# A change to a kernel

A Trainium2 kernel in Tile for eight cores. Each change is traced through the code before it is run; then its result is given, and at the end why.

## The inputs

From the reference program:

~~~python
kernel_name = 'mk_adj_resnorm_d4_adj_r2_8c1f83'
~~~

The reference program's inputs, by name, type and shape, before any split over the cores:

~~~text
x: bfloat16 [8, 1024, 128]
adj: bfloat16 [8, 1024, 1024]
L0_gnn_Wq: bfloat16 [128, 128]
L0_gnn_bq: bfloat16 [128]
L0_gnn_Wk: bfloat16 [128, 128]
L0_gnn_Wv: bfloat16 [128, 128]
L0_gnn_bv: bfloat16 [128]
L1_gnn_W: bfloat16 [128, 128]
L1_gnn_b: bfloat16 [128]
L2_gnn_W: bfloat16 [128, 128]
L2_gnn_a: bfloat16 [4, 64]
L3_gnn_B: bfloat16 [128, 128]
~~~

## The kernel

This version passes the check below.

~~~python
import concourse.bass as bass
from concourse import libnrt, mybir
from concourse.masks import make_identity
F32 = mybir.dt.float32
BF = mybir.dt.bfloat16
ALU = mybir.AluOpType
AF = mybir.ActivationFunctionType
CORES = ("core_a", "core_b", "hbm")
NB = 8
P = 128
EPS = 1e-5
W_MASK = 131072.0
C_EXP = 10000.0 / 131072.0
QSCALE = (1.0 / 128.0 ** 0.5) / C_EXP
NPIECE = 4
ARRIVALS = 80
NF0 = 30
NF1 = 0
NF2 = 16
NF4 = 20
def input_shard_spec():
    return {"x": (CORES, None, None), "adj": (CORES, None, None)}
def rank0_of(arm):
    chip = arm.pa.phys // 8
    for phys in range(8 * chip, 8 * chip + 8):
        a = libnrt.ArmIdentity(phys + 128 * arm.node_id_4, n=512)
        if a.logical % 8 == 0:
            return a.pa
    raise AssertionError
def kernel(tc, ins, outs):
    nc = tc.nc
    x_d = ins["x"]
    adj_d = ins["adj"]
    ET = mybir.EngineType
    with tc.sbuf_pool(name="big", bufs=1) as sb, \
         tc.sbuf_pool(name="work", bufs=3) as wk, \
         tc.tile_pool(name="dram", bufs=1, space=bass.MemoryType.DRAM) as dr, \
         tc.psum_pool(name="ps", bufs=1) as ps:
        with tc.manual_schedule(engines={ET.PE, ET.Activation, ET.DVE, ET.Pool, ET.SP}):
            emit(tc, nc, ins, outs, x_d, adj_d, sb, wk, dr, ps)
DVE1 = (2, 4, 6)
POOL3 = 7
POOL_M = 6
def plan_l2():
    hop = 0.15
    late = 0.6
    act_q = [("T", 3), ("T", 2), (0, 0), (1, 0), ("T", 1)] + [(ib, 0) for ib in range(2, NB)]
    act_q += [(ib, 1) for ib in range(NB) if ib not in DVE1]
    dve_q, pool_q = [], []
    for ib in range(NB):
        dve_q.append(("max", (ib, 3)))
        dve_q.append(("max", (ib, 2)))
        if ib in DVE1:
            dve_q.append(("max", (ib, 1)))
        if ib in (1, 2):
            pool_q.append(("diag", ib - 1))
        if ib < POOL3:
            pool_q.append(("mulp", (ib, 3)))
        dve_q.append(("mulv", (ib, 2)))
        if ib in DVE1:
            dve_q.append(("mulv", (ib, 1)))
        if ib >= POOL3:
            dve_q.append(("mulv", (ib, 3)))
    cost = {"max": 0.40, "mulv": 0.60, "mulp": 2.07, "mm": 0.62, "act": 1.02, "acc": 0.2, "accq": 0.27}
    free = {"act": 0.0, "dve": 2.8, "pool": 3.2, "pe": 1.8}
    done, events = {}, []
    slots = [0.0, 0.0]
    accs = [("accq", ib) for ib in range(NB)]
    ready = {("accq", ib): 3.0 + 0.3 * ib for ib in range(NB)}
    mm_q = list(act_q)
    n_acc = NB + 4 * NB
    def run_simple(q, eng):
        progress = False
        while q:
            kind, u = q[0]
            if kind == "diag":
                q.pop(0)
                events.append((free[eng], kind, u))
                free[eng] += 1.36
                continue
            dep = ("T", u[1]) if kind == "max" else ("max", u)
            if dep not in done:
                break
            t = max(free[eng], done[dep] + hop)
            q.pop(0)
            free[eng] = t + cost[kind]
            done[(kind if kind == "max" else "mul", u)] = free[eng]
            events.append((t, kind, u))
            if kind != "max":
                accs.append(("acc", u))
                ready[("acc", u)] = free[eng] + late
            progress = True
        return progress
    while n_acc:
        while run_simple(dve_q, "dve") or run_simple(pool_q, "pool"):
            pass
        cand = []
        if mm_q:
            cand.append((max(free["pe"], min(slots)), 0, ("mm", mm_q[0])))
        for k, a in enumerate(accs):
            cand.append((max(free["pe"], ready[a]), 1, a))
        t, _, (kind, u) = min(cand, key=lambda c: (c[0], c[1]))
        free["pe"] = t + cost[kind]
        events.append((t, kind, u))
        if kind == "mm":
            mm_q.pop(0)
            ta = max(free["act"], free["pe"] + hop)
            free["act"] = ta + cost["act"]
            events.append((ta, "act", u))
            slots[slots.index(min(slots))] = free["act"] + hop
            if u[0] == "T":
                done[u] = free["act"]
            else:
                accs.append(("acc", u))
                ready[("acc", u)] = free["act"] + late
        else:
            accs.remove((kind, u))
            n_acc -= 1
    order = [(k, u) for _, k, u in sorted(events, key=lambda e: e[0])]
    tail = [u for k, u in order if k == "acc"][-4:]
    return [(k, u) for k, u in order if not (k == "acc" and u in tail)], tail
def emit(tc, nc, ins, outs, x_d, adj_d, sb, wk, dr, ps):
    V_, S_, G_, PE_ = nc.vector, nc.scalar, nc.gpsimd, nc.tensor
    def st_tile(shape, dt, name):
        return ps.tile(shape, dt, name=name, tag="st", bufs=2)
    def b1_tile(shape, dt, name):
        return ps.tile(shape, dt, name=name, tag="b1", bufs=3)
    def mm(out, lhsT, rhs, start, stop):
        PE_.matmul(out, lhsT=lhsT, rhs=rhs, start=start, stop=stop, skip_group_check=True)
    xT = sb.tile([P, NB, P], BF, name="xT")
    x = sb.tile([P, NB, P], BF, name="x")
    wq = sb.tile([P, P], BF, name="wq")
    wk_ = sb.tile([P, P], BF, name="wk_")
    wv = sb.tile([P, P], BF, name="wv")
    w1 = sb.tile([P, P], BF, name="w1")
    wvT = sb.tile([P, P], BF, name="wvT")
    w1T = sb.tile([P, P], BF, name="w1T")
    w2T = sb.tile([P, P], BF, name="w2T")
    w2 = sb.tile([P, P], BF, name="w2")
    b3 = sb.tile([P, P], BF, name="b3")
    bq = sb.tile([P, 1], BF, name="bq")
    bv = sb.tile([1, P], BF, name="bv")
    b1b = sb.tile([P, P], BF, name="b1b")
    a2 = sb.tile([P, 2], BF, name="a2")
    A = sb.tile([P, NB, 1024], BF, name="A")
    AT = sb.tile([P, NB, 1024], BF, name="AT")
    xv = x_d[0].rearrange("(b p) f -> p b f", p=P)
    av = adj_d[0].rearrange("(b p) m -> p b m", p=P)
    def load_at(lo, hi):
        nc.sync.dma_start_transpose(out=AT[:, :, lo * P:hi * P], in_=adj_d[0, lo * P:hi * P, :])
    S_.dma_start(out=wk_[:], in_=ins["L0_gnn_Wk"][:, :])
    S_.dma_start(out=bq[:], in_=ins["L0_gnn_bq"][:].rearrange("(p o) -> p o", o=1))
    S_.dma_start(out=wv[:], in_=ins["L0_gnn_Wv"][:, :])
    nc.sync.dma_start(out=wq[:], in_=ins["L0_gnn_Wq"][:, :])
    nc.sync.dma_start_transpose(out=xT[:].rearrange("f b p -> f (b p)"), in_=x_d[0])
    load_at(0, 1)
    load_at(1, 2)
    nc.sync.dma_start(out=x[:], in_=xv)
    for b in range(2, NB):
        load_at(b, b + 1)
    for g in range(4):
        nc.sync.dma_start(out=A[:, 2 * g:2 * g + 2, :], in_=av[:, 2 * g:2 * g + 2, :])
    S_.preload_act_table_set("natural_log_exp_and_others")
    idn = sb.tile([P, P], BF, name="idn")
    make_identity(nc, idn[:])
    G_.dma_start(out=bv[:], in_=ins["L0_gnn_bv"][:].rearrange("(o p) -> o p", o=1))
    G_.dma_start(out=b1b[:], in_=ins["L1_gnn_b"][:].rearrange("(o p) -> o p", o=1).to_broadcast([P, P]))
    G_.dma_start(out=w2[:], in_=ins["L2_gnn_W"][:, :])
    G_.dma_start(out=w1[:], in_=ins["L1_gnn_W"][:, :])
    for s in range(2):
        G_.dma_start(out=a2[:, s:s + 1],
                     in_=ins["L2_gnn_a"][:, s * 32:(s + 1) * 32].rearrange("h (d o) -> h d o", o=1))
    G_.dma_start(out=b3[:], in_=ins["L3_gnn_B"][:, :])
    warm = sb.tile([P, P], BF, name="warm")
    V_.memset(warm[:], 0.0)
    misc = ps.tile([P, 512], F32, name="misc", tag="misc", bufs=1)
    def fill(n):
        for _ in range(n):
            mm(misc[:, 384:512], warm[:], warm[:], True, True)
    fill(NF0)
    ones1 = sb.tile([1, P], BF, name="ones1")
    V_.memset(ones1[:], 1.0)
    onec = sb.tile([P, 1], BF, name="onec")
    V_.memset(onec[:], 1.0)
    nbig = sb.tile([P, 1], F32, name="nbig")
    V_.memset(nbig[:], -10000.0)
    epst = sb.tile([P, 1], F32, name="epst")
    V_.memset(epst[:], EPS)
    hsel = sb.tile([P, 4], BF, name="hsel")
    V_.memset(hsel[:], 0.0)
    for h in range(4):
        V_.memset(hsel[32 * h:32 * h + 32, h:h + 1], 1.0)
    V = sb.tile([P, NB, P + 1], BF, name="V")
    V_.memset(V[:, :, P:P + 1], 1.0)
    widn = sb.tile([P, P], BF, name="widn")
    V_.tensor_scalar(out=widn[:], in0=idn[:], scalar1=W_MASK, scalar2=None, op0=ALU.mult)
    idn100 = sb.tile([P, P], BF, name="idn100")
    V_.tensor_scalar(out=idn100[:], in0=idn[:], scalar1=100.0, scalar2=None, op0=ALU.mult)
    g_ps = b1_tile([P, P + 1], F32, "g_ps")
    mm(g_ps[:, 0:P], wq[:], wk_[:], True, False)
    mm(g_ps[:, P:P + 1], wk_[:], bq[:], False, True)
    G = sb.tile([P, P], BF, name="G")
    g0 = sb.tile([P, 1], F32, name="g0")
    g0s = sb.tile([P, 1], F32, name="g0s")
    V_.tensor_copy(out=G[:], in_=g_ps[:, 0:P])
    V_.tensor_copy(out=g0[:], in_=g_ps[:, P:P + 1])
    V_.tensor_scalar(out=g0s[:], in0=g0[:], scalar1=QSCALE, scalar2=None, op0=ALU.mult)
    mm(misc[:, 0:P], wv[:], idn[:], True, True)
    S_.copy(out=wvT[:], in_=misc[:, 0:P])
    U = sb.tile([P, NB, P], BF, name="U")
    u_ps = [b1_tile([P, 4, P], F32, "u_ps") for _ in range(2)]
    for hf in range(2):
        mm(u_ps[hf][:], G[:], xT[:, 4 * hf:4 * hf + 4, :], True, True)
    for lo, hi in ((0, 1), (1, 4)):
        V_.tensor_scalar(out=U[:, lo:hi, :], in0=u_ps[0][:, lo:hi, :], scalar1=g0[:], scalar2=QSCALE, op0=ALU.add, op1=ALU.mult)
    S_.activation(out=U[:, 4:8, :], in_=u_ps[1][:], func=AF.Identity, bias=g0s[:], scale=QSCALE)
    def values(hf):
        v_ps = b1_tile([P, 4, P], F32, "v_ps")
        for k in range(4):
            mm(v_ps[:, k, :], xT[:, 4 * hf + k, :], wvT[:], k == 0, False)
        mm(v_ps[:], ones1[:], bv[:].unsqueeze(1).to_broadcast([1, 4, P]), False, True)
        if hf == 0:
            V_.tensor_copy(out=V[:, 0:4, 0:P], in_=v_ps[:])
        else:
            S_.copy(out=V[:, 4:8, 0:P], in_=v_ps[:])
    abd = sb.tile([P, 8], BF, name="abd")
    a2f = sb.tile([P, 2], F32, name="a2f")
    wa = sb.tile([P, 8], BF, name="wa")
    warep = sb.tile([P, 4, P], BF, name="warep")
    chk = sb.tile([P, NB * 11], F32, name="chk")
    rz0 = chk[:, 0:NB]
    rs = chk[:, NB:2 * NB]
    cnt = chk[:, 2 * NB:3 * NB]
    u = chk[:, 3 * NB:7 * NB].rearrange("p (b h) -> p b h", h=4)
    tj = chk[:, 7 * NB:11 * NB].rearrange("p (b h) -> p b h", h=4)
    def ln_stats(y, mv, b):
        st = wk.tile([P, 6], F32, name="bnst", tag="bnst", bufs=12)
        V_.bn_stats(out=st[:], in_=y)
        V_.bn_aggr(out=mv[:, b, :], in_=st[:])
    def ln_rstd(var, rstd, bias):
        n = rstd.shape[1]
        lnv = wk.tile([P, NB], F32, name="lnv", tag="lnv", bufs=4)
        if bias is not None:
            S_.activation(out=lnv[:, 0:n], in_=var, func=AF.Ln, bias=bias)
        else:
            S_.activation(out=lnv[:, 0:n], in_=var, func=AF.Ln)
        S_.activation(out=rstd, in_=lnv[:, 0:n], func=AF.Exp, scale=-0.5)
    def var_of(mv, lo, hi):
        return mv[:, lo:hi, 1:2].rearrange("p b o -> p (b o)")
    def blk(t, i, j):
        return t[:, i, j * P:(j + 1) * P]
    M = sb.tile([P, NB, 1024], BF, name="M")
    MT = sb.tile([P, NB, 1024], BF, name="MT")
    x1 = sb.tile([P, NB, P], BF, name="x1")
    x1r = sb.tile([P, NB, P], BF, name="x1r")
    mv0 = sb.tile([P, NB, 2], F32, name="mv0")
    rstd0 = sb.tile([P, NB], F32, name="rstd0")
    y0, pT, c0 = [None] * NB, [None] * NB, [None] * NB
    def scores(b):
        s_ps = st_tile([P, NB, P], F32, "s_ps")
        for hf in range(2):
            mm(s_ps[:, 4 * hf:4 * hf + 4, :], widn[:], AT[:, 4 * hf:4 * hf + 4, b * P:(b + 1) * P], True, False)
        for kb in range(NB):
            mm(s_ps[:, kb, :], xT[:, kb, :], U[:, b, :], False, kb % 4 == 3)
        pT[b] = wk.tile([P, NB, P], BF, name="pT", tag="pT")
        S_.activation(out=pT[b][:], in_=s_ps[:], func=AF.Exp, scale=C_EXP, bias=nbig[:])
    def context(b):
        c = c0[b] = b1_tile([P, P + 1], F32, "c_ps")
        for kb in range(NB):
            mm(c[:], pT[b][:, kb, :], V[:, kb, :], kb == 0, kb == NB - 1)
    def post0(b):
        c = c0[b]
        V_.reciprocal(out=rz0[:, b:b + 1], in_=c[:, P:P + 1])
        y0[b] = wk.tile([P, P], F32, name="y0", tag="y0", bufs=4)
        V_.scalar_tensor_tensor(out=y0[b][:], in0=c[:, 0:P], scalar=rz0[:, b:b + 1], in1=x[:, b, :], op0=ALU.mult, op1=ALU.add)
        ln_stats(y0[b][:], mv0, b)
    def rstd_0(b):
        ln_rstd(var_of(mv0, b, b + 1), rstd0[:, b:b + 1], epst[:])
    def apply0(b):
        V_.tensor_scalar(out=x1[:, b, :], in0=y0[b][:], scalar1=mv0[:, b, 0:1], scalar2=rstd0[:, b:b + 1], op0=ALU.subtract, op1=ALU.mult)
    def mask_t(b):
        V_.tensor_scalar(out=MT[:, :, b * P:(b + 1) * P], in0=AT[:, :, b * P:(b + 1) * P], scalar1=1e-8, scalar2=None, op0=ALU.is_gt)
    def mask_n(b):
        (V_ if b >= POOL_M else G_).tensor_scalar(out=M[:, b, :], in0=A[:, b, :], scalar1=1e-8, scalar2=None, op0=ALU.is_gt)
    scores(0)
    values(0)
    values(1)
    scores(1)
    mask_t(0)
    mask_t(1)
    Y = sb.tile([P, NB, P + 1], BF, name="Y")
    V_.memset(Y[:, :, P:P + 1], 1.0)
    x1T = [None] * NB
    tps, yps = [None] * NB, [None] * NB
    def l1_tr(b):
        tps[b] = b1_tile([P, P], BF, "x1T_ps")
        PE_.transpose(tps[b][:], x1[:, b, :], idn[:])
    def l1_evac(b):
        x1T[b] = wk.tile([P, P], BF, name="x1T", tag="x1T", bufs=4)
        V_.tensor_copy(out=x1T[b][:], in_=tps[b][:])
    def l1_mm(b):
        mm(misc[:, (b % 2) * P:(b % 2) * P + P], x1T[b][:], w1T[:], True, True)
    def l1_bias(b):
        V_.tensor_tensor(out=Y[:, b, 0:P], in0=misc[:, (b % 2) * P:(b % 2) * P + P], in1=b1b[:], op=ALU.add)
    for b in range(NB):
        if b >= 3:
            l1_tr(b - 3)
        if b >= 4:
            l1_mm(b - 4)
        context(b)
        if b + 2 < NB:
            scores(b + 2)
        if b == 0:
            mm(misc[:, 0:P], w1[:], idn[:], True, True)
            mm(misc[:, P:2 * P], w2[:], idn[:], True, True)
            V_.tensor_copy(out=a2f[:], in_=a2[:])
            for s in range(2):
                V_.tensor_scalar(out=abd[:, 4 * s:4 * s + 4], in0=hsel[:], scalar1=a2f[:, s:s + 1], scalar2=None, op0=ALU.mult)
        if b == 3:
            V_.tensor_copy(out=wa[:], in_=misc[:, 256:264])
            G_.tensor_copy(out=warep[:], in_=wa[:, 4:8].unsqueeze(2).to_broadcast([P, 4, P]))
            for k in range(POOL_M):
                mask_n(k)
        if b >= 3:
            l1_evac(b - 3)
        if b >= 4:
            l1_bias(b - 4)
        post0(b)
        if b > 0:
            apply0(b - 1)
        rstd_0(b)
        if b == 0:
            S_.copy(out=w1T[:], in_=misc[:, 0:P])
            S_.copy(out=w2T[:], in_=misc[:, P:2 * P])
        if b == 2:
            mm(misc[:, 256:264], w2T[:], abd[:], True, True)
        if b < 3:
            mask_t(b + 2)
    o1 = [st_tile([P, 3, P + 1], F32, "o1"), st_tile([P, 3, P + 1], F32, "o1"), b1_tile([P, 2, P + 1], F32, "o1")]
    G3 = ((0, 3), (3, 6), (6, 8))
    def aggregate(m):
        for nb in range(NB):
            mm(o1[nb // 3][:, nb % 3, :], blk(AT, m, nb), Y[:, m, :], m == 0 and nb % 3 == 0, False)
    for m in range(2):
        aggregate(m)
    l1_tr(NB - 3)
    l1_mm(NB - 4)
    l1_evac(NB - 3)
    l1_bias(NB - 4)
    aggregate(2)
    l1_tr(NB - 2)
    l1_mm(NB - 3)
    l1_evac(NB - 2)
    apply0(NB - 1)
    l1_bias(NB - 3)
    for m in range(3, 5):
        aggregate(m)
    l1_tr(NB - 1)
    l1_mm(NB - 2)
    l1_evac(NB - 1)
    l1_bias(NB - 2)
    aggregate(NB - 3)
    l1_mm(NB - 1)
    l1_bias(NB - 1)
    for b in range(5, NB):
        mask_t(b)
    for m in range(NB - 2, NB):
        aggregate(m)
    rsp1 = sb.tile([P, NB], F32, name="rsp1")
    eps1 = sb.tile([P, NB], F32, name="eps1")
    for g, (lo, hi) in enumerate(G3):
        V_.tensor_copy(out=rs[:, lo:hi].unsqueeze(2), in_=o1[g][:, :, P:P + 1])
    scr = dr.tile([NB * P], F32, name="scr")
    rspi = sb.tile([P, NB], F32, name="rspi")
    nc.sync.dma_start(out=scr[:].rearrange("(b p) -> p b", p=P), in_=rs)
    nc.sync.dma_start(out=rspi[:], in_=scr[:].rearrange("(p b) -> p b", b=NB))
    x2 = sb.tile([P, NB, P], BF, name="x2")
    mv1 = sb.tile([P, NB, 2], F32, name="mv1")
    var1 = sb.tile([P, NB], F32, name="var1")
    rstd1 = sb.tile([P, NB], F32, name="rstd1")
    nmr1 = sb.tile([P, NB], F32, name="nmr1")
    r1 = wk.tile([P, NB, P], BF, name="r1", tag="r1", bufs=1)
    for g, (lo, hi) in enumerate(G3):
        S_.activation(out=r1[:, lo:hi, :], in_=o1[g][:, :, 0:P], func=AF.Relu, scale=99.0)
    def x1_rs(b, eng):
        if eng is S_:
            S_.activation(out=x1r[:, b, :], in_=x1[:, b, :], func=AF.Copy, scale=rs[:, b:b + 1])
        else:
            eng.tensor_scalar(out=x1r[:, b, :], in0=x1[:, b, :], scalar1=rs[:, b:b + 1], scalar2=None, op0=ALU.mult)
    for b in range(6):
        x1_rs(b, V_)
    for b in range(6, NB):
        x1_rs(b, S_)
    V_.scalar_tensor_tensor(out=eps1[:], in0=rs, scalar=EPS * 1e4, in1=rs, op0=ALU.mult, op1=ALU.mult)
    fill(NF1)
    for g, (lo, hi) in enumerate(G3):
        mm(o1[g][:, :, 0:P], idn100[:], x1r[:, lo:hi, :], False, False)
        mm(o1[g][:, :, 0:P], idn[:], r1[:, lo:hi, :], False, True)
    def nmr_1(g):
        sl = slice(*G3[g])
        V_.scalar_tensor_tensor(out=nmr1[:, sl].unsqueeze(2), in0=mv1[:, sl, 0:1], scalar=-1.0, in1=rstd1[:, sl].unsqueeze(2), op0=ALU.mult, op1=ALU.mult)
    def apply1(b, on_act):
        z = o1[b // 3][:, b % 3, 0:P]
        if on_act:
            S_.activation(out=x2[:, b, :], in_=z, func=AF.Identity, scale=rstd1[:, b:b + 1], bias=nmr1[:, b:b + 1])
        else:
            V_.tensor_scalar(out=x2[:, b, :], in0=z, scalar1=mv1[:, b, 0:1], scalar2=rstd1[:, b:b + 1], op0=ALU.subtract, op1=ALU.mult)
    def vars_1(g):
        lo, hi = G3[g]
        for b in range(lo, hi):
            V_.bn_aggr(out=mv1[:, b, :], in_=st1[b][:])
        V_.tensor_tensor(out=var1[:, lo:hi], in0=var_of(mv1, lo, hi), in1=eps1[:, lo:hi], op=ALU.add)
    def rstd_1(g):
        lo, hi = G3[g]
        ln_rstd(var1[:, lo:hi], rstd1[:, lo:hi], None)
    x2T = sb.tile([P, NB, P], BF, name="x2T")
    nq = sb.tile([P, NB, 4], F32, name="nq")
    q = sb.tile([P, NB, 4], F32, name="q")
    Z = sb.tile([P, NB, 4, 33], BF, name="Z")
    ZQ = sb.tile([P, NB, 2, 33], BF, name="ZQ")
    D = sb.tile([P, NB, 2, P], BF, name="D")
    s_all = misc[:, 136:200].rearrange("p (b c) -> p b c", c=8)
    T = sb.tile([P, 3, 1024], BF, name="T")
    whp = [None, None]
    def l2_t(hf):
        sl = slice(4 * hf, 4 * hf + 4)
        t_ps = st_tile([P, 4, P], BF, "x2T_ps")
        for k in range(4):
            PE_.transpose(t_ps[:, k, :], x2[:, 4 * hf + k, :], idn[:])
        if hf == 0:
            S_.copy(out=x2T[:, sl, :], in_=t_ps[:])
        else:
            V_.tensor_copy(out=x2T[:, sl, :], in_=t_ps[:])
    def l2_s():
        for k in range(NB):
            mm(s_all[:, k, :], x2T[:, k, :], wa[:], True, True)
        S_.activation(out=tj, in_=s_all[:, :, 4:8], func=AF.Exp, scale=0.8)
        S_.activation(out=q[:], in_=s_all[:, :, 0:4], func=AF.Exp, scale=-0.8)
        S_.activation(out=u, in_=s_all[:, :, 0:4], func=AF.Exp)
    def l2_wh(hf):
        whp[hf] = b1_tile([P, 4, 4, 32], F32, "wh")
        for k in range(4):
            mm(whp[hf][:, k, :, :], x2T[:, 4 * hf + k, :], w2[:], k == 0, k == 3)
    slots = {}
    def do_mm(u):
        t = slots[u] = st_tile([P, NB, P], F32, "m_ps")
        if u[0] == "T":
            for hf in range(2):
                mm(t[:, 4 * hf:4 * hf + 4, :], warep[:, u[1], :], x2T[:, 4 * hf:4 * hf + 4, :], True, True)
        else:
            ib, h = u
            for jb in range(NB):
                mm(t[:, jb, :], blk(MT, jb, ib), D[:, jb, h, :], jb % 4 == 0, jb % 4 == 3)
    def diag(hf, h):
        for jb in range(4 * hf, 4 * hf + 4):
            if h == 1:
                G_.tensor_scalar(out=D[:, jb, h, :], in0=idn[:], scalar1=tj[:, jb, h:h + 1], scalar2=0.0, op0=ALU.mult, op1=ALU.add)
            else:
                V_.tensor_scalar(out=D[:, jb, h, :], in0=idn[:], scalar1=tj[:, jb, h:h + 1], scalar2=None, op0=ALU.mult)
    def zrow(hf):
        sl = slice(4 * hf, 4 * hf + 4)
        V_.tensor_tensor(out=Z[:, sl, :, 0:32], in0=whp[hf][:], in1=u[:, sl, :].unsqueeze(3).to_broadcast([P, 4, 4, 32]), op=ALU.mult)
        G_.tensor_copy(out=Z[:, sl, :, 32:33], in_=u[:, sl, :].unsqueeze(3))
    def zq(hf):
        sl = slice(4 * hf, 4 * hf + 4)
        G_.tensor_tensor(out=ZQ[:, sl, :, :], in0=Z[:, sl, 0:2, :], in1=q[:, sl, 0:2].unsqueeze(3).to_broadcast([P, 4, 2, 33]), op=ALU.mult)
    st1 = {}
    def bn1(b):
        st1[b] = wk.tile([P, 6], F32, name="bnst", tag="bnst", bufs=12)
        V_.bn_stats(out=st1[b][:], in_=o1[b // 3][:, b % 3, 0:P])
    for b in range(3):
        bn1(b)
    vars_1(0)
    rstd_1(0)
    for b in range(3, 6):
        bn1(b)
    nmr_1(0)
    vars_1(1)
    apply1(0, True)
    rstd_1(1)
    for b in range(6, 8):
        bn1(b)
    vars_1(2)
    apply1(1, True)
    rstd_1(2)
    apply1(2, True)
    apply1(3, False)
    nmr_1(2)
    apply1(4, False)
    apply1(5, False)
    apply1(6, True)
    apply1(7, True)
    fill(NF2)
    l2_t(0)
    l2_t(1)
    l2_s()
    do_mm(("T", 3))
    l2_wh(0)
    l2_wh(1)
    do_mm(("T", 2))
    diag(0, 0)
    diag(1, 0)
    V_.tensor_scalar(out=nq[:], in0=q[:], scalar1=-1.0, scalar2=None, op0=ALU.mult)
    zrow(0)
    zq(0)
    zrow(1)
    zq(1)
    V_.tensor_scalar(out=rsp1[:], in0=rs, scalar1=1.0, scalar2=None, op0=ALU.add)
    for b in range(POOL_M, NB):
        mask_n(b)
    o2 = [b1_tile([P, 3, 4, 33], F32, "o2") for _ in range(3)]
    first = [True] * 3
    def acc2(jb, h0, h1, lhsT, rhs, last):
        g = jb // 3
        mm(o2[g][:, jb % 3, h0:h1, :], lhsT, rhs, first[g], last)
        first[g] = False
    pa, pd = {}, {}
    def dve_max(ib, h):
        t = pd[ib, h] = wk.tile([P, 1024], BF, name="pd", tag="pd", bufs=8)
        V_.tensor_scalar(out=t[:], in0=T[:, h - 1, :], scalar1=q[:, ib, h:h + 1], scalar2=None, op0=ALU.max)
    def mask_mul(ib, h, eng):
        t = pd[ib, h]
        eng.tensor_tensor(out=t[:], in0=t[:], in1=M[:, ib, :], op=ALU.mult)
    def acc(ib, h, jbs=range(NB), last=False):
        for jb in jbs:
            p = pa[ib, h][:, jb, :] if (ib, h) in pa else blk1(pd[ib, h], jb)
            acc2(jb, h, h + 1, p, Z[:, ib, h, :], last and (jb % 3 == 2 or jb == NB - 1))
    def blk1(t, jb):
        return t[:, jb * P:(jb + 1) * P]
    def acc_q(ib):
        n = 1 if ib in DVE1 else 2
        for jb in range(NB):
            acc2(jb, 0, n, blk(M, ib, jb), ZQ[:, ib, 0:n, :], False)
    def bcast_exp(h, tb):
        S_.activation(out=T[:, h - 1, :], in_=tb[:], func=AF.Exp, scale=0.8)
    def do_act(u):
        if u[0] == "T":
            S_.activation(out=T[:, u[1] - 1, :], in_=slots[u][:].rearrange("p b j -> p (b j)"), func=AF.Exp, scale=0.8)
        else:
            ib, h = u
            t = pa[u] = wk.tile([P, NB, P], BF, name="pa", tag="pa", bufs=6)
            S_.activation(out=t[:], in_=slots[u][:], func=AF.Relu, bias=nq[:, ib, h:h + 1])
    def count(ib):
        for jb in range(NB):
            mm(misc[:, 200 + jb:201 + jb], blk(M, ib, jb), onec[:], ib == 0 and jb == 0, ib == NB - 1 and jb == NB - 1)
        if ib == NB - 1:
            V_.tensor_copy(out=cnt, in_=misc[:, 200:208])
    plan, tail = plan_l2()
    n_mm = 0
    for kind, u in plan:
        if kind == "mm":
            n_mm += 1
            if 3 <= n_mm < 3 + NB:
                count(n_mm - 3)
        if kind == "mm":
            if u not in slots:
                do_mm(u)
        elif kind == "act":
            do_act(u)
        elif kind == "max":
            dve_max(*u)
        elif kind == "mulv":
            mask_mul(*u, V_)
        elif kind == "mulp":
            mask_mul(*u, G_)
        elif kind == "acc":
            acc(*u)
        elif kind == "diag":
            diag(u, 1)
        elif kind == "accq":
            acc_q(u)
    for jbs in (range(0, 3), range(3, 6), range(6, 8)):
        for k, u in enumerate(tail):
            acc(*u, jbs, k == len(tail) - 1)
    eps3 = sb.tile([P, NB], F32, name="eps3")
    V_.tensor_scalar(out=eps3[:], in0=rspi[:], scalar1=1.0, scalar2=EPS, op0=ALU.add, op1=ALU.mult)
    dx3 = sb.tile([P, NB, P], BF, name="dx3")
    xd = sb.tile([P, NB, P], BF, name="xd")
    mv2 = sb.tile([P, NB, 2], F32, name="mv2")
    var2 = sb.tile([P, NB], F32, name="var2")
    rd2 = sb.tile([P, NB], F32, name="rd2")
    nmr2 = sb.tile([P, NB], F32, name="nmr2")
    y2 = [st_tile([P, 3, P], F32, "y2"), st_tile([P, 3, P], F32, "y2"), misc[:, 0:256].rearrange("p (b f) -> p b f", b=2)]
    def rng(g):
        n = min(3, NB - 3 * g)
        return n, slice(3 * g, 3 * g + n)
    rz2s = {}
    def recip2(g):
        n, sl = rng(g)
        rz2s[g] = wk.tile([P, 3, 4], F32, name="rz2", tag="rz2")
        V_.reciprocal(out=rz2s[g][:, 0:n, :].unsqueeze(3), in_=o2[g][:, 0:n, :, 32:33])
    def norm2(g):
        n, sl = rng(g)
        rz2 = rz2s[g]
        t = wk.tile([P, 3, 4, 32], BF, name="t2", tag="t2")
        V_.tensor_tensor(out=t[:, 0:n, :, :], in0=o2[g][:, 0:n, :, 0:32], in1=rz2[:, 0:n, :].unsqueeze(3).to_broadcast([P, n, 4, 32]), op=ALU.mult)
        mm(y2[g][:, 0:n, :], idn[:], x2[:, sl, :], True, False)
        mm(y2[g][:, 0:n, :], idn[:], t[:, 0:n, :, :].rearrange("p b h d -> p b (h d)"), False, True)
    bst = {}
    def bn2(g, k):
        st = bst[g, k] = wk.tile([P, 6], F32, name="bnst", tag="bnst", bufs=12)
        V_.bn_stats(out=st[:], in_=y2[g][:, k, :])
    def aggr2(g):
        n, sl = rng(g)
        for k in range(n):
            V_.bn_aggr(out=mv2[:, 3 * g + k, :], in_=bst[g, k][:])
        V_.scalar_tensor_tensor(out=var2[:, sl], in0=var_of(mv2, 3 * g, 3 * g + n), scalar=EPS, in1=rsp1[:, sl], op0=ALU.add, op1=ALU.mult)
        if g == 0:
            rstd_2(0)
    def rstd_2(g):
        n, sl = rng(g)
        ln_rstd(var2[:, sl], rd2[:, sl], None)
    def nmr_2(g):
        n, sl = rng(g)
        V_.scalar_tensor_tensor(out=nmr2[:, sl].unsqueeze(2), in0=mv2[:, sl, 0:1], scalar=-1.0, in1=rd2[:, sl].unsqueeze(2), op0=ALU.mult, op1=ALU.mult)
    def apply2(g, ks, on_act):
        for k in ks:
            b = 3 * g + k
            if on_act:
                S_.activation(out=dx3[:, b, :], in_=y2[g][:, k, :], func=AF.Identity, scale=rd2[:, b:b + 1], bias=nmr2[:, b:b + 1])
            else:
                V_.tensor_scalar(out=dx3[:, b, :], in0=y2[g][:, k, :], scalar1=mv2[:, b, 0:1], scalar2=rd2[:, b:b + 1], op0=ALU.subtract, op1=ALU.mult)
            G_.tensor_scalar(out=xd[:, b, :], in0=dx3[:, b, :], scalar1=rsp1[:, b:b + 1], scalar2=0.0, op0=ALU.mult, op1=ALU.add)
    for g in range(3):
        recip2(g)
    for g in range(3):
        norm2(g)
    fl = b1_tile([P, 512], F32, "fl")
    for _ in range(NF4):
        mm(fl[:, 0:P], warm[:], warm[:], True, True)
    for k in range(3):
        bn2(0, k)
    aggr2(0)
    for k in range(3):
        bn2(1, k)
    nmr_2(0)
    aggr2(1)
    apply2(0, (0, 1), True)
    rstd_2(1)
    apply2(0, (2,), True)
    bn2(2, 0)
    bn2(2, 1)
    aggr2(2)
    rstd_2(2)
    apply2(1, (0, 1), False)
    nmr_2(2)
    apply2(1, (2,), False)
    apply2(2, (0, 1), True)
    a_ps = [b1_tile([P, 512], F32, "a_ps") for _ in range(2)]
    xdT_ps = b1_tile([P, NB, P], BF, "xdT_ps")
    for m in range(NB):
        for hf in range(2):
            mm(a_ps[hf][:], dx3[:, m, :], AT[:, m, 512 * hf:512 * hf + 512], m == 0, False)
        mm(a_ps[m // 4][:, (m % 4) * P:(m % 4) * P + P], dx3[:, m, :], idn[:], False, m % 4 == 3 and m == NB - 1)
        if m == NB - 3:
            for b in range(NB):
                PE_.transpose(xdT_ps[:, b, :], xd[:, b, :], idn[:])
    xdT = sb.tile([P, NB * P], BF, name="xdT")
    aT = sb.tile([P, NB * P], BF, name="aT")
    V_.tensor_copy(out=xdT[:].rearrange("p (b n) -> p b n", b=NB), in_=xdT_ps[:])
    S_.copy(out=aT[:, 0:512], in_=a_ps[0][:])
    V_.tensor_copy(out=aT[:, 512:1024], in_=a_ps[1][:])
    aTv = aT[:].rearrange("p (n c) -> p c n", c=NB)
    xdTv = xdT[:].rearrange("p (n c) -> p c n", c=NB)
    mv3 = sb.tile([P, NB, 2], F32, name="mv3")
    var3 = sb.tile([P, NB], F32, name="var3")
    rstd3 = sb.tile([P, NB], F32, name="rstd3")
    nmr3 = sb.tile([P, NB], F32, name="nmr3")
    mine = sb.tile([P, NB, P], BF, name="mine")
    y3 = [st_tile([P, 4, P], F32, "y3") for _ in range(2)]
    for b in range(NB):
        mm(y3[b // 4][:, b % 4, :], xdTv[:, b, :], idn[:], b % 4 == 0, False)
    for b in range(NB):
        mm(y3[b // 4][:, b % 4, :], aTv[:, b, :], b3[:], False, b % 4 == 3)
    ov = outs[0].rearrange("r (p b) f -> p r (b f)", b=NB)
    def bn3(j):
        for b in (2 * j, 2 * j + 1):
            st = bst[3, b] = wk.tile([P, 6], F32, name="bnst", tag="bnst", bufs=12)
            V_.bn_stats(out=st[:], in_=y3[b // 4][:, b % 4, :])
    def aggr3(j):
        sl = slice(2 * j, 2 * j + 2)
        for b in (2 * j, 2 * j + 1):
            V_.bn_aggr(out=mv3[:, b, :], in_=bst[3, b][:])
        V_.tensor_tensor(out=var3[:, sl], in0=var_of(mv3, 2 * j, 2 * j + 2), in1=eps3[:, sl], op=ALU.add)
    def rstd_3(j):
        sl = slice(2 * j, 2 * j + 2)
        ln_rstd(var3[:, sl], rstd3[:, sl], None)
    def nmr_3(j):
        sl = slice(2 * j, 2 * j + 2)
        V_.scalar_tensor_tensor(out=nmr3[:, sl].unsqueeze(2), in0=mv3[:, sl, 0:1], scalar=-1.0, in1=rstd3[:, sl].unsqueeze(2), op0=ALU.mult, op1=ALU.mult)
    def apply3(b, on_act):
        y = y3[b // 4][:, b % 4, :]
        if on_act:
            S_.activation(out=mine[:, b, :], in_=y, func=AF.Identity, scale=rstd3[:, b:b + 1], bias=nmr3[:, b:b + 1])
        else:
            V_.tensor_scalar(out=mine[:, b, :], in0=y, scalar1=mv3[:, b, 0:1], scalar2=rstd3[:, b:b + 1], op0=ALU.subtract, op1=ALU.mult)
    def own(lo, hi):
        S_.dma_start(out=ov[:, 0:1, lo * P:hi * P], in_=mine[:, lo:hi, :].rearrange("p b f -> p (b f)").unsqueeze(1))
    bn3(0)
    aggr3(0)
    rstd_3(0)
    bn3(1)
    nmr_3(0)
    aggr3(1)
    apply3(0, True)
    apply3(1, True)
    rstd_3(1)
    bn3(2)
    nmr_3(1)
    aggr3(2)
    apply3(2, True)
    rstd_3(2)
    apply3(3, True)
    own(0, 4)
    bn3(3)
    aggr3(3)
    apply3(4, False)
    rstd_3(3)
    apply3(5, False)
    apply3(6, False)
    apply3(7, False)
    own(4, 8)
    ev = [sb.tile([P, 7, 256], BF, name=f"ev{j}") for j in range(NPIECE)]
    fab = libnrt.fabric_of("TRN2")
    with tc.collective(replica_groups=[list(range(8))], shared_outs=[e[:] for e in ev], sems=NPIECE) as cc:
        for arm in tc.SwitchCoreId([mybir.EngineType.Pool, mybir.EngineType.SP], n=128):
            r = arm.logical % 8
            t = rank0_of(arm)
            if r == 0:
                cc.wait_entry_barrier(synchronizes=[ev[0][:]])
                for j in range(NPIECE):
                    cc.wait_inc(cc.sems[j], ARRIVALS, acquire=[ev[j][:]])
                    nc.sync.dma_start(out=ov[:, 1:8, 256 * j:256 * j + 256], in_=ev[j][:])
            else:
                mask = fab.reachable_engines(arm.pa.rid, arm.pa.se_id, t.rid, t.se_id)
                for j in range(NPIECE):
                    cc.remote_dma(ev[j][:, r - 1, :], mine[:, 2 * j:2 * j + 2, :].rearrange("p b f -> p (b f)"),
                                  remote_sem=cc.sems[j], pid=t.pnc, routing_id=t.rid, dma_engine_mask=mask)
~~~

## The check

Each version is built for the chip and then run in the instruction-level simulator with its race detector on. The run must end, and the outputs must be finite and agree with the reference within bounds. A version can fail by a data race, a semaphore race, a deadlock, NaN or inf, wrong values, a read of memory that it has not written, or a refusal by the build. The simulator fills memory that was never written with NaN and refuses most reads of bytes that still belong to an earlier tile. Tile gives a tile its slot at its first write; tiles of one tag take their slots in the order in which the code first writes them, while other ready work may be reordered; a deadlock over slots is found when the kernel is built.

## Change 1, to the kernel above

~~~diff
--- before.py
+++ after.py
@@ -38,8 +38,8 @@
          tc.psum_pool(name="ps", bufs=1) as ps:
         with tc.manual_schedule(engines={ET.PE, ET.Activation, ET.DVE, ET.Pool, ET.SP}):
             emit(tc, nc, ins, outs, x_d, adj_d, sb, wk, dr, ps)
-DVE1 = (2, 4, 6)
-POOL3 = 7
+DVE1 = (2, 5)
+POOL3 = 6
 POOL_M = 6
 def plan_l2():
     hop = 0.15
@@ -66,7 +66,7 @@
     done, events = {}, []
     slots = [0.0, 0.0]
     accs = [("accq", ib) for ib in range(NB)]
-    ready = {("accq", ib): 3.0 + 0.3 * ib for ib in range(NB)}
+    ready = {("accq", ib): 3.6 + 0.3 * ib for ib in range(NB)}
     mm_q = list(act_q)
     n_acc = NB + 4 * NB
     def run_simple(q, eng):
@@ -516,7 +516,7 @@
         first[g] = False
     pa, pd = {}, {}
     def dve_max(ib, h):
-        t = pd[ib, h] = wk.tile([P, 1024], BF, name="pd", tag="pd", bufs=8)
+        t = pd[ib, h] = wk.tile([P, 1024], BF, name="pd", tag="pd", bufs=12)
         V_.tensor_scalar(out=t[:], in0=T[:, h - 1, :], scalar1=q[:, ib, h:h + 1], scalar2=None, op0=ALU.max)
     def mask_mul(ib, h, eng):
         t = pd[ib, h]
@@ -538,13 +538,11 @@
             S_.activation(out=T[:, u[1] - 1, :], in_=slots[u][:].rearrange("p b j -> p (b j)"), func=AF.Exp, scale=0.8)
         else:
             ib, h = u
-            t = pa[u] = wk.tile([P, NB, P], BF, name="pa", tag="pa", bufs=6)
+            t = pa[u] = wk.tile([P, NB, P], BF, name="pa", tag="pa", bufs=10)
             S_.activation(out=t[:], in_=slots[u][:], func=AF.Relu, bias=nq[:, ib, h:h + 1])
     def count(ib):
         for jb in range(NB):
             mm(misc[:, 200 + jb:201 + jb], blk(M, ib, jb), onec[:], ib == 0 and jb == 0, ib == NB - 1 and jb == NB - 1)
-        if ib == NB - 1:
-            V_.tensor_copy(out=cnt, in_=misc[:, 200:208])
     plan, tail = plan_l2()
     n_mm = 0
     for kind, u in plan:
@@ -569,6 +567,7 @@
             diag(u, 1)
         elif kind == "accq":
             acc_q(u)
+    V_.tensor_copy(out=cnt, in_=misc[:, 200:208])
     for jbs in (range(0, 3), range(3, 6), range(6, 8)):
         for k, u in enumerate(tail):
             acc(*u, jbs, k == len(tail) - 1)
~~~

### Trace

**Step 1. The hunks in order.**
- `DVE1 = (2, 5)` and `POOL3 = 6` alter which units of layer 2 take the max form on the Vector engine and which masks GpSimd multiplies. They touch `plan_l2`, `acc_q`, and the sequence of tags `pa`, `pd` and `st`.
- `3.6 + 0.3 * ib` moves the modelled time of `accq`, and so the code order on the Tensor engine.
- `bufs=12` for `pd` and `bufs=10` for `pa` add four slots of 2048 bytes each, 16 KiB per partition in all.
- The copy `cnt <- misc[:, 200:208]` moves from `count(7)` to after the plan loop.

**Step 2. Is every unit still covered once?** `act_q` takes `(ib, 0)` for eight rows and `(ib, 1)` for ib in 0, 1, 3, 4, 6, 7: 14 units. The Vector queue takes max for heads 3 and 2 of every row, plus head 1 of rows 2 and 5: 18 units. 14 + 18 = 32, which matches `n_acc = NB + 4 * NB` less the eight `accq`.

The multiplies: head 2 and the two head-1 units on Vector; head 3 on GpSimd for rows 0–5 and on Vector for rows 6 and 7 (`if ib >= POOL3`). The two conditions are complementary.

The relu form computes tj·relu-type terms and needs the q-term back, which `acc_q` adds with `n = 1 if ib in DVE1 else 2`. Rows 2 and 5 add it for head 0 only, and their head 1 uses max. Both places read the same constant, so the algebra stays consistent.

**Step 3. The plan's first trips.** T3: mm 1.8–2.42, act 2.57–3.59. T2: mm 2.42–3.04, act 3.59–4.61. At that point PE is free at 3.04 and the earliest slot at 3.74.

`accq` 0 has a candidate time of 3.6 and goes first, ending at 3.87. mm (0,0) follows at 3.87, `accq` 1 at 4.49, mm (1,0) at 4.76, `accq` 2 at 5.38 and `accq` 3 at 5.65. mm T1 runs 5.92–6.54, and its act 6.69–7.71.

Vector: max(0,3) 3.74, max(0,2) 4.76, mulv(0,2) 5.31; row 1 from 5.91; row 2 from 7.46, with max(2,1) at 8.26, after T1's 7.71.

**Step 4. Does the first write into each `o2` bank still start it?** The first accumulation is `accq` 0 at 3.6, before any `acc` (the earliest is ready at 6.51). For jb = 0, 3, 6 `first[g]` is true, so those matmuls carry start and cover heads 0–1 of one block. The Trainium skill's PSUM page says the start flag clears the written-bits of the whole bank over the quadrants written, and later matmuls without it overwrite where the bit is clear. Heads 2 and 3 and the other blocks therefore overwrite first and add afterwards. `o2` is 3·4·33 = 396 fp32, inside one bank.

**Step 5. Is `D[:, :, 1, :]` written in code before a mm of head 1?** GpSimd: mulp(0,3) 4.29–6.36, diag 0 at 6.36, mulp(1,3) 7.72–9.79, diag 1 at 9.79–11.15. The first head-1 product is (0,1), the twelfth mm. It needs the slot of the tenth, (6,0), whose act ends no sooner than 7.71 + 5·1.02 = 12.81. Sorted by time, both `diag` events precede it.

**Step 6. Can a slot of `pd` deadlock?** Index order: rows 0 and 1 hold 0–3; row 2 holds 4–6; row 3 7–8; row 4 9–10; row 5 11–13; row 6 14–15; row 7 16–17. With 12 slots, six later tiles reuse one:
- 12 = (5,2), at about 13.36, needs `acc` of (0,3), ready 6.96.
- 13 needs (0,2), ready 6.51.
- 14 = (6,3), at 15.36, needs (1,2), ready 8.06.
- 15 needs (1,3), ready 10.39.
- 16 = (7,3), at 17.51, needs (2,2), ready 9.86.
- 17 needs (2,1), ready 10.46.

Each has more than 3 units of margin against a short PE backlog, and the release stands earlier in the code than the new write.

**Step 7. Can the withheld tail close a cycle?** The last `acc` events are ready near 20: (5,3) at 17.36 + 2.07 + 0.6 = 20.03, (7,3) at 20.26, then (6,1) and (7,1) after acts ending near 20–21. In `pd` these are indices 11 and 16; 11 + 12 = 23 is beyond 17. In `pa` they are 12 and 13 of 14; plus 10 is beyond the end. If PE backlog swaps in (7,2), index 17, the same bound holds. No later `pd` or `pa` tile waits for a tail accumulation.

**Step 8. `pa` slots.** Only indices 10–13, (3,1), (4,1), (6,1), (7,1), reuse slots, those of (0,0), (1,0), (2,0), (3,0). Their accumulations become ready at 6.26 for (0,0) and about 11 for (3,0), while (3,1) begins past 15. `st` with two slots follows the model's own `slots`: each mm is placed after the act two before it.

**Step 9. Space.** The four [128, 8, 1024] matrices take 65536 bytes, `ev` 14336, thirteen 2048-byte items 26624, `V` and `Y` 4128, `Z`, `ZQ`, `D`, `T` 13408, and the remaining small tiles about 5500: about 129500. The work pool: `pd` 24576, `pa` 20480, `pT` 6144, `t2` 2304, `y0` and `r1` 2048 each, and about 2000 more: about 59600. The total is near 189000 bytes. The SBUF page gives about 208 KiB usable, 212992 bytes, leaving some 23 KiB.

**Step 10. Is `misc[:, 200:208]` complete and intact at the moved copy?** There are 17 mm events, so `3 <= n_mm < 11` calls `count(0)` to `count(7)`, the last at (6,0). The columns are fully written before the loop ends. The next writer of that bank is `norm2(2)` through `y2[2] = misc[:, 0:256]`, whose start overwrites 200–207. It stands after the copy in the code, on another engine, so Tile orders it behind the read.

Does the wait loop back? The copy needs only `count` matmuls, already ahead on PE; the tail accumulations do not need the copy. Tail matmuls write `o2`, in other banks than `misc`, so no collision arises. Vector may read PSUM and write `chk` in fp32. `cnt` has no later reader.

**Step 11. New neighbours.** `mask_mul` for (6,3) on Vector and max(5,1) use the same legal operand forms, bf16 tensors in SBUF starting at partition 0. `M` rows 6 and 7 are written by `mask_n` before the plan.

**Step 12. Weighing.** No fault was found. The riskiest new access is the moved read of `misc[:, 200:208]` beside the later overwrite by `norm2(2)`; it is closed by the copy's place before `tail` and by Tile's same-bank ordering. Next is `pd` reuse by (7,3), closed by the earlier `acc` of (2,2). The forecast is a pass.

Verdict before the run: it passes the check (chance of passing: 93 in 100).

### Result

The version passed the check.

## Why change 1 passed

A near version deadlocked:

~~~text
concourse.bass_interp.DeadlockException: Deadlock detected!
Tile pa_1266 (needed by I-1267, InstActivation from kernel.py::542) is waiting for a slot of tag 'pa' (without tag= or offset=, a tile's tag is its name) of pool 'work' (bufs=6); all of that tag's slots are held by pa_1074, pa_1114, pa_1142, pa_1176, pa_1205, pa_1237.
Tile m_ps_1300 (needed by I-1301, InstMatmult from kernel.py::129) is waiting for a slot of tag 'st' of pool 'ps' (bufs=2); all of that tag's slots are held by m_ps_1239, m_ps_1268.
If the tiles on a line above must be live at the same time, raise bufs= for their tag or give some of them another tag.
[cut]
~~~

From that version to this one:

~~~diff
--- before.py
+++ after.py
@@ -517,5 +517,5 @@
     pa, pd = {}, {}
     def dve_max(ib, h):
-        t = pd[ib, h] = wk.tile([P, 1024], BF, name="pd", tag="pd", bufs=8)
+        t = pd[ib, h] = wk.tile([P, 1024], BF, name="pd", tag="pd", bufs=12)
         V_.tensor_scalar(out=t[:], in0=T[:, h - 1, :], scalar1=q[:, ib, h:h + 1], scalar2=None, op0=ALU.max)
     def mask_mul(ib, h, eng):
@@ -539,5 +539,5 @@
         else:
             ib, h = u
-            t = pa[u] = wk.tile([P, NB, P], BF, name="pa", tag="pa", bufs=6)
+            t = pa[u] = wk.tile([P, NB, P], BF, name="pa", tag="pa", bufs=10)
             S_.activation(out=t[:], in_=slots[u][:], func=AF.Relu, bias=nq[:, ib, h:h + 1])
     def count(ib):
~~~

`pa` is the place that could most easily have broken. With `DVE1 = (2, 5)` fourteen units take the relu form, and the code order of accumulations comes from `plan_l2`. There, equal times go to the earliest entry of `accs`, so the `max` accumulations queued after T1 pass ahead of the later relu ones. Recounted, (5,0) is ready at 12.53 but placed at 19.06, after the product of (7,1) at 18.24.

With six slots, the activation of (4,1) is `pa` tile 11 and needs the slot of tile 5, (5,0). The product of (7,1) needs an `st` slot held by (4,1) and (6,1). On PE the accumulation of (5,0) stands behind that product: a cycle. The message fits: `pa_1266` is (4,1), the `st` holders `m_ps_1239` and `m_ps_1268` are (4,1) and (6,1), and `m_ps_1300` is (7,1). The recounted event order reproduces those id gaps.

With `bufs=10`, tiles 10–13 reuse (0,0), (1,0), (2,0), (3,0), accumulated at 10.90, 11.72, 14.78 and 14.98, all earlier in the code than the activation of (3,1) at 16.01. The rule comes from code and message: a slot's last reader must not stand behind work that waits for that slot.

The kernel before had six slots under its own constants' order; that order is not recounted here.

The trace in hindsight. Step 8 decided it. Its conclusion holds, but it compares ready times, while the code order of `acc` decides the release.

False: step 4, "the earliest is ready at 6.51": (0,0) is ready at 6.26. Step 7 names the tail as (5,3), (7,3), (6,1), (7,1): recounted, it is (3,1), (4,1), (6,1), (7,1), which are `pa` tiles 10–13, so no later `pa` tile waits for them. Step 7, "acts ending near 20–21": 19.07 and 20.09. Step 8, "about 11 for (3,0)": 10.49, placed at 14.98. Step 9, "thirteen 2048-byte items": twelve, 24576 bytes. Step 9, "about 5500" for the small tiles: near 6760 by the printed shapes; the two errors nearly cancel, and the total still fits.

The pass settles the slots and the space at the build, and the order of the moved `cnt` copy in the simulator; a chip was not run. No step rests on left-out lines.

To carry over. When a planned issue order or the set of units using a rotating tag changes, find where in the code each slot's last reader stands, not when its data is ready, and check that it does not follow a product waiting on the same chain.
